# A change to a kernel

A Trainium2 kernel in Tile for eight cores. Each change is traced through the code before it is run; then its result is given, and at the end why.

## The inputs

From the reference program:

~~~python
kernel_name = 'mk_adj_resnorm_d2_adj_r2_dfb6c8'
~~~

The reference program's inputs, by name, type and shape, before any split over the cores:

~~~text
x: bfloat16 [128, 64, 384]
adj: bfloat16 [128, 64, 64]
L0_gnn_wq: bfloat16 [384, 384]
L0_gnn_bq: bfloat16 [384]
L0_gnn_wk: bfloat16 [384, 384]
L0_gnn_bk: bfloat16 [384]
L0_gnn_wv: bfloat16 [384, 384]
L0_gnn_bv: bfloat16 [384]
L0_gnn_wo: bfloat16 [384, 384]
L0_gnn_bo: bfloat16 [384]
L0_gnn_w1: bfloat16 [384, 1536]
L0_gnn_b1: bfloat16 [1536]
L0_gnn_w2: bfloat16 [1536, 384]
L0_gnn_b2: bfloat16 [384]
L0_gnn_alpha1: bfloat16 [384]
L0_gnn_gamma1: bfloat16 [384]
L0_gnn_alpha2: bfloat16 [384]
L0_gnn_gamma2: bfloat16 [384]
L1_gnn_Wl: bfloat16 [2, 384, 384]
L1_gnn_bl: bfloat16 [2, 384]
L1_gnn_Ws: bfloat16 [2, 384, 384]
L1_gnn_bs: bfloat16 [2, 384]
L1_gnn_Wr: bfloat16 [2, 384, 384]
L1_gnn_br: bfloat16 [2, 384]
L1_gnn_ln_w: bfloat16 [2, 384]
L1_gnn_ln_b: bfloat16 [2, 384]
~~~

## The kernel

This version passes the check below.

~~~python
import concourse.tile as tile
import concourse.bass as bass
from concourse import mybir
from concourse.libnrt import PhysicalAddress, get_dma_mask_from_physical, logical_to_physical_core_id
BF = mybir.dt.bfloat16
F32 = mybir.dt.float32
ACTF = mybir.ActivationFunctionType
ALU = mybir.AluOpType
AX = mybir.AxisListType
D = 384
NP = 4
SHARD = ("core_a", "core_b", "hbm")
def input_shard_spec():
    return {"x": (SHARD, None, None), "adj": (SHARD, None, None)}
SCHED = """
q0 v q0*9 z v a0 v a1 a0 q1*4 a1 a0 q1*2 a0 q1*2 a0 q1*2 a1 a2 a1 w*2 a2 a1 a0 w*2 m
a2 a3 a2 a1 a3 w*2 a2 w*2 f0*3 a2 f0*2 a3 f0*2 a3 f0*2 a3 f0*3 y0 a3 y0 y1 f1*4 y0 y1 f1*4 y1 f1*4
w*10 g00 y2 g01 g00*2 y2 g00 g01*2 g00 y2 g01 y3 g01 g02 g00 y3 g01 g02*2 g02 y3
"""
SCHED2 = """
g02 g03 g10 g03*2 g03 g02 g10*2 g03 g10 g11 g10 g03 g11*2 g11 g12 g11 g10 g12*2 g10 g12 g13 g12 g11 g13*2 g11 g13 g12 g13 g12 g13 g13
g00 g01 g02 g03 g10 g11 g12 g13 m
"""
def bc(ap, axis, n):
    a = ap.unsqueeze(axis)
    shape = list(a.shape)
    shape[axis] = n
    return a.to_broadcast(shape)
def kernel(tc: tile.TileContext, ins: dict, outs: list) -> None:
    nc = tc.nc
    out = outs[0].rearrange("b n d -> (b n) d")
    x = ins["x"].rearrange("b n d -> (b n) d")
    adj = ins["adj"]
    V, S, G, T = nc.vector, nc.scalar, nc.gpsimd, nc.tensor
    SC_ATT = 48 ** -0.5
    SC_GNN = 384 ** -0.5
    group = [list(range(8))]
    with tc.sbuf_pool(name="cst", bufs=1) as cst, tc.sbuf_pool(name="act", bufs=1) as act, tc.sbuf_pool(
        name="wk", bufs=2
    ) as wk, tc.psum_pool(name="ps", bufs=1) as ps:
        TAGS = {"m": 3, "s": 2, "t": 1, "o": 2}
        def P1(shape, dt, nm, tag="m"):
            return ps.tile(shape, dt, tag=tag, bufs=TAGS[tag], name=nm)
        NOSYNC = mybir.DependencyInfo(mybir.DependencyClass.NoSync, mybir.DependencyReason.DATA)
        x_sb = act.tile([128, 8, D], BF, name="x_sb")
        xr = x.rearrange("(t p) d -> p t d", p=128)
        nc.sync.dma_start(out=x_sb[:, 0:2, :], in_=xr[:, 0:2, :])
        rowsA = cst.tile([8, 128], BF, name="rowsA")
        V.memset(rowsA[:], 0.0)
        for nm, dst in (("L0_gnn_bq", rowsA[0:4]), ("L0_gnn_bk", rowsA[4:8])):
            nc.sync.dma_start(out=dst.rearrange("p (h c) -> p h c", h=2)[:, :, 0:48],
                              in_=ins[nm].rearrange("(p h c) -> p h c", h=2, c=48))
        nc.sync.dma_start(out=x_sb[:, 2:4, :], in_=xr[:, 2:4, :])
        def wload(nm, src, eng, kt=3, t=None):
            if t is None:
                t = cst.tile([128, kt, src.shape[1]], BF, name=nm)
            eng.dma_start(out=t[:, :, :], in_=src.rearrange("(k p) d -> p k d", p=128))
            return t
        rows = cst.tile([28, 128], BF, name="rows")
        V.memset(rows[0:4], 0.0)
        ident = cst.tile([128, 128], BF, name="ident")
        G.memset(ident[:], 0.0)
        G.affine_select(out=ident[:], in_=ident[:], compare_op=ALU.not_equal, fill=1.0, base=0,
                        pattern=[[-1, 128]], channel_multiplier=1)
        wqk_d = wk.tile([128, 2, 3, D], BF, name="wqk_d", tag="big", bufs=2)
        wq_d = wload("wq_d", ins["L0_gnn_wq"], nc.scalar, t=wqk_d[:, 0])
        wk_d = wload("wk_d", ins["L0_gnn_wk"], nc.scalar, t=wqk_d[:, 1])
        def vrow(eng, nm, r0, n):
            src = ins[nm] if isinstance(nm, str) else nm
            eng.dma_start(out=rows[r0:r0 + n], in_=src.rearrange("(r c) -> r c", c=128))
        for eng, nm, dst in ((nc.gpsimd, "L0_gnn_bv", rows[0:4]),):
            eng.dma_start(
                out=dst.rearrange("p (h c) -> p h c", h=2)[:, :, 0:48],
                in_=ins[nm].rearrange("(p h c) -> p h c", h=2, c=48),
            )
        for nm, r0, n in (("L0_gnn_b1", 4, 12), ("L0_gnn_alpha1", 16, 3), ("L0_gnn_gamma1", 19, 3),
                          (ins["L1_gnn_ln_w"][0], 22, 3), (ins["L1_gnn_ln_b"][0], 25, 3)):
            vrow(nc.gpsimd, nm, r0, n)
        wv_d = wload("wv_d", ins["L0_gnn_wv"], nc.sync)
        adjA = cst.tile([128, NP, 2, 64], BF, name="adjA")
        adjr = adj.rearrange("(q s) i j -> s i q j", s=2)
        for s in range(2):
            nc.sync.dma_start(out=adjA[s * 64:(s + 1) * 64].rearrange("p a g j -> p (a g) j"), in_=adjr[s])
        nc.sync.dma_start(out=x_sb[:, 4:8, :], in_=xr[:, 4:8, :])
        wo_p = cst.tile([128, 4, D], BF, name="wo_p")
        V.memset(wo_p[:], 0.0)
        wor = ins["L0_gnn_wo"].rearrange("(p h c) d -> h c p d", h=2, c=48)
        for hh in range(2):
            nc.sync.dma_start(out=wo_p[hh * 64:hh * 64 + 48], in_=wor[hh])
        def brow(nm, src):
            t = cst.tile([128, D], BF, name=nm)
            nc.sync.dma_start(out=t[:], in_=(src if isinstance(src, bass.AP) else src[:]).partition_broadcast(128))
            return t
        bo_r = brow("bo_r", ins["L0_gnn_bo"])
        al1_r = brow("al1_r", ins["L0_gnn_alpha1"])
        ga1_r = brow("ga1_r", ins["L0_gnn_gamma1"])
        b2_r = brow("b2_r", ins["L0_gnn_b2"])
        ga2_r = brow("ga2_r", ins["L0_gnn_gamma2"])
        w1 = wload("w1", ins["L0_gnn_w1"], nc.sync)
        wg_all = wk.tile([128, 6, 3, D], BF, name="wg_all", tag="big2", bufs=1)
        wg_raw = []
        for l in range(2):
            for ci, c in enumerate(("Wl", "Ws", "Wr")):
                wg_raw.append(wload(f"raw{c}{l}", ins[f"L1_gnn_{c}"][l], nc.sync, t=wg_all[:, l * 3 + ci]))
        w2 = wload("w2", ins["L0_gnn_w2"], nc.sync, kt=12)
        al2_r = brow("al2_r", ins["L0_gnn_alpha2"])
        blr = cst.tile([128, 2, D], BF, name="blr")
        bs_r = cst.tile([128, 2, D], BF, name="bs_r")
        for l in range(2):
            nc.sync.dma_start(out=blr[0:64, l, :], in_=ins["L1_gnn_bl"][l].partition_broadcast(64))
            nc.sync.dma_start(out=blr[64:128, l, :], in_=ins["L1_gnn_br"][l].partition_broadcast(64))
        for l in range(2):
            nc.sync.dma_start(out=bs_r[:, l, :], in_=ins["L1_gnn_bs"][l].partition_broadcast(128))
        lnw_r = brow("lnw_r", ins["L1_gnn_ln_w"][1])
        lnb_r = brow("lnb_r", ins["L1_gnn_ln_b"][1])
        wq_p = cst.tile([128, 3, 8, 64], BF, name="wq_p")
        wk_p = cst.tile([128, 3, 8, 64], BF, name="wk_p")
        V.memset(wq_p[:, :, :, 48:64], 0.0)
        V.memset(wk_p[:, :, :, 48:64], 0.0)
        neghalf = cst.tile([128, 8], F32, name="neghalf")
        V.memset(neghalf[:], -0.5)
        vbd = [cst.tile([128, 16, 2, 64], BF, name=f"vbd{i}") for i in range(2)]
        V.memset(vbd[0][:], 0.0)
        S.copy(out=wk_p[:, :, :, 0:48], in_=wk_d.rearrange("p k (h c) -> p k h c", c=48))
        V.tensor_copy(out=wq_p[:, :, :, 0:48], in_=wq_d.rearrange("p k (h c) -> p k h c", c=48))
        pv = cst.tile([128, 36], F32, name="pv")
        bqs = cst.tile([128, 4], F32, name="bqs")
        bvT = cst.tile([128, 4], BF, name="bvT")
        c_att = cst.tile([128, D], BF, name="c_att")
        BQ, BK, B1, AL1, GA1, LW, LB = 0, 4, 12, 24, 27, 30, 33
        def vecs():
            pa_ps = P1([128, 8], BF, "pa_ps", "o")
            T.transpose(pa_ps[:], rowsA[:], ident[0:8, 0:8])
            V.tensor_copy(out=pv[:, 0:8], in_=pa_ps[:])
            V.tensor_scalar(out=bqs[:], in0=pv[:, 0:4], scalar1=SC_ATT, scalar2=None, op0=ALU.mult)
            yield
            pv_ps = P1([128, 28], BF, "pv_ps", "o")
            T.transpose(pv_ps[:], rows[:], ident[0:28, 0:28])
            V.tensor_copy(out=pv[:, 8:36], in_=pv_ps[:])
            V.tensor_copy(out=bvT[:], in_=pv[:, 8:12])
            ca_ps = P1([128, D], F32, "ca_ps", "o")
            for hp in range(4):
                T.matmul(ca_ps[:], lhsT=bvT[:, hp:hp + 1].to_broadcast([128, 128]), rhs=wo_p[:, hp, :],
                         start=hp == 0, stop=hp == 3)
            V.tensor_tensor(out=c_att[:], in0=ca_ps[:], in1=bo_r[:], op=ALU.add)
            yield
        gb_r = cst.tile([128, D], BF, name="gb_r")
        G.tensor_tensor(out=gb_r[:], in0=ga1_r[:], in1=b2_r[:], op=ALU.add)
        def pow_rstd(v, n, nm):
            r = wk.tile([128, n], F32, name=nm + "r")
            G.tensor_tensor(out=r[:], in0=v[:], in1=neghalf[:, 0:n], op=ALU.pow)
            return r
        def rstd_of(var_ap, n, mulc, eps, nm):
            v = wk.tile([128, n], F32, name=nm + "v")
            V.tensor_scalar(out=v[:], in0=var_ap, scalar1=mulc, scalar2=eps, op0=ALU.mult, op1=ALU.add)
            return pow_rstd(v, n, nm)
        x1T = [act.tile([128, 3, 512], BF, name=f"x1T{c}") for c in range(2)]
        x1b = act.tile([128, 8, D], BF, name="x1b")
        st8 = {}
        warm = P1([128, 128], F32, "warm", "o")
        for i in range(26):
            T.matmul(warm[:], lhsT=ident[:], rhs=ident[:], start=True, stop=True)
        xTs, QKs = {}, {}
        def qkv(c):
            xT = wk.tile([128, 3, 512], BF, name="xT", bufs=2)
            xTs[c] = xT
            for p in range(2):
                xp = P1([128, 3, 256], BF, "xT_ps")
                for g in range(2):
                    for k in range(3):
                        T.transpose(xp[:, k, g * 128:(g + 1) * 128], x_sb[:, c * 4 + p * 2 + g, k * 128:(k + 1) * 128], ident[:])
                V.tensor_copy(out=xT[:, :, p * 256:(p + 1) * 256], in_=xp[:])
                yield
            QK = wk.tile([128, 2, 4, 512], BF, name="QK", tag="big", bufs=2)
            QKs[c] = QK
            QT, KT = QK[:, 0], QK[:, 1]
            for m in range(4):
                for (W, O, eng) in ((wq_p, QT, 0), (wk_p, KT, 1)):
                    qp = P1([128, 512], F32, "qk_ps")
                    for k in range(3):
                        T.matmul(qp[:], lhsT=W[:, k, 2 * m:2 * m + 2, :].rearrange("p h c -> p (h c)"), rhs=xT[:, k, :],
                                 start=k == 0, stop=k == 2)
                    if eng == 0:
                        S.activation(out=O[:, m, :], in_=qp[:], func=ACTF.Identity, bias=bqs[:, m:m + 1], scale=SC_ATT)
                    elif m % 2:
                        V.tensor_scalar(out=O[:, m, :], in0=qp[:], scalar1=pv[:, BK + m:BK + m + 1], scalar2=None, op0=ALU.add)
                    else:
                        S.activation(out=O[:, m, :], in_=qp[:], func=ACTF.Identity, bias=pv[:, BK + m:BK + m + 1])
                    yield
        def late():
            V.memset(vbd[1][:], 0.0)
            yield
        def attn(pr):
            c, pp = pr // 2, pr % 2
            t0 = pp * 256
            vb = vbd[pr % 2]
            for g in range(2):
                vp = P1([128, 384], F32, "v_ps")
                for s in range(2):
                    tk = t0 + g * 128 + s * 64
                    for k in range(3):
                        for hh in range(2):
                            T.matmul(
                                vp[hh * 64:(hh + 1) * 64, s * 192:(s + 1) * 192],
                                lhsT=xTs[c][:, k, tk:tk + 64],
                                rhs=wv_d[:, k, :].rearrange("p (a h c) -> p a h c", h=2, c=48)[:, :, hh, :],
                                start=k == 0, stop=k == 2)
                for hh in range(2):
                    S.copy(out=vb[hh * 64:(hh + 1) * 64, g * 8:(g + 1) * 8, hh, 0:48],
                           in_=vp[hh * 64:(hh + 1) * 64].rearrange("p (a c) -> p a c", c=48))
            sp = [P1([128, 8, 64], F32, f"s_ps{hh}", "s") for hh in range(2)]
            for g in range(2):
                for hp in range(4):
                    for s in range(2):
                        tk = t0 + g * 128 + s * 64
                        for hh in range(2):
                            T.matmul(
                                sp[hh][s * 64:(s + 1) * 64, g * 4 + hp, :],
                                lhsT=QKs[c][:, 0][hh * 64:hh * 64 + 48, hp, tk:tk + 64],
                                rhs=QKs[c][:, 1][hh * 64:hh * 64 + 48, hp, tk:tk + 64],
                                start=g == 0 and hp == 0, stop=False, skip_group_check=True)
            for hh in range(2):
                T.matmul(sp[hh][:].rearrange("p (g h) j -> p g h j", g=2), lhsT=ident[:], rhs=bc(adjA[:, pr], 2, 4),
                         start=False, stop=True, skip_group_check=True)
            mx = wk.tile([128, 2, 8], BF, name="mx")
            ee = wk.tile([128, 8, 2, 64], BF, name="ee")
            su = wk.tile([128, 16], F32, name="su")
            for hh in range(2):
                V.tensor_reduce(out=mx[:, hh, :], in_=sp[hh][:], axis=AX.X, op=ALU.max, negate=True)
            yield
            for hh in range(2):
                T.matmul(sp[hh][:], lhsT=ident[:], rhs=bc(mx[:, hh, :], 2, 64), start=False, stop=True, skip_group_check=True)
                st8["exp"] = S.activation(out=ee[:, :, hh, :], in_=sp[hh][:], func=ACTF.Exp)
            V.tensor_reduce(out=su[:], in_=ee[:].rearrange("p a h j -> p (a h) j"), axis=AX.X, op=ALU.add)
            rc = wk.tile([128, 16], BF, name="rc")
            with nc.allow_low_precision("bf16 softmax weights"):
                V.reciprocal(out=rc[:], in_=su[:])
            Pm = wk.tile([128, 16, 64], BF, name="Pm")
            eef = ee[:].rearrange("p a h j -> p (a h) j")
            V.tensor_tensor(out=Pm[:, 0:10], in0=eef[:, 0:10], in1=bc(rc[:, 0:10], 2, 64), op=ALU.mult)
            G.tensor_tensor(out=Pm[:, 10:16], in0=eef[:, 10:16], in1=bc(rc[:, 10:16], 2, 64), op=ALU.mult)
            yield
            ptp = P1([128, 8, 128], BF, "pt_ps", "t")
            for a in range(8):
                T.transpose(ptp[:, a, :], Pm[:, 2 * a:2 * a + 2].rearrange("p h j -> p (h j)"), ident[:])
            PT = wk.tile([128, 8, 128], BF, name="PT")
            V.tensor_copy(out=PT[:], in_=ptp[:])
            yield
            ssq = wk.tile([128, 2], F32, name="ssq")
            cTs = []
            r1s = []
            for g in range(2):
                t = pr * 2 + g
                cp = P1([128, 4, 128], F32, "c_ps", "o")
                for hp in range(4):
                    for s in range(2):
                        T.matmul(cp[:, hp, s * 64:(s + 1) * 64], lhsT=vb[:, g * 8 + s * 4 + hp].rearrange("p h c -> p (h c)"),
                                 rhs=PT[:, g * 4 + hp, s * 64:(s + 1) * 64], start=True, stop=True)
                cT = wk.tile([128, 4, 128], BF, name="cT", bufs=4)
                S.copy(out=cT[:], in_=cp[:])
                cTs.append(cT)
            yield
            for g in range(2):
                t = pr * 2 + g
                cT = cTs[g]
                xc = wk.tile([128, D], BF, name="xc", tag="p384", bufs=8)
                G.tensor_tensor(out=xc[:], in0=x_sb[:, t], in1=c_att[:], op=ALU.add)
                op_ = P1([128, D], F32, "o_ps", "o")
                for hp in range(4):
                    T.matmul(op_[:], lhsT=cT[:, hp, :], rhs=wo_p[:, hp, :], start=hp == 0, stop=hp == 3)
                r1 = wk.tile([128, D], BF, name="r1", tag="v384", bufs=14)
                V.tensor_tensor(out=r1[:], in0=op_[:], in1=xc[:], op=ALU.add)
                jk = wk.tile([128, D], BF, name="jk", tag="jk", bufs=1)
                S.activation(out=jk[:], in_=r1[:], func=ACTF.Square, accum_out=ssq[:, g:g + 1])
                r1s.append(r1)
            rs = rstd_of(ssq[:], 2, 1.0 / D, 1e-6, "rs1")
            xns = []
            for g in range(2):
                xn = wk.tile([128, D], BF, name="xn", tag="v384", bufs=14)
                V.tensor_scalar(out=xn[:], in0=r1s[g][:], scalar1=rs[:, g:g + 1], scalar2=None, op0=ALU.mult)
                xns.append(xn)
            yield
            xnp = P1([128, 3, 256], BF, "xn_ps", "t")
            for g in range(2):
                t = pr * 2 + g
                xn = xns[g]
                for k in range(3):
                    T.transpose(xnp[:, k, g * 128:(g + 1) * 128], xn[:, k * 128:(k + 1) * 128], ident[:])
                xa = wk.tile([128, D], BF, name="xa", tag="p384", bufs=8)
                G.tensor_tensor(out=xa[:], in0=xn[:], in1=al1_r[:], op=ALU.mult)
                G.tensor_tensor(out=x1b[:, t], in0=xa[:], in1=gb_r[:], op=ALU.add)
                G.tensor_tensor(out=x_sb[:, t], in0=x_sb[:, t], in1=ga2_r[:], op=ALU.add)
            for k in range(3):
                V.tensor_scalar(out=x1T[c][:, k, t0:t0 + 256], in0=xnp[:, k, :], scalar1=pv[:, AL1 + k:AL1 + k + 1],
                                scalar2=pv[:, GA1 + k:GA1 + k + 1], op0=ALU.mult, op1=ALU.add)
        def masks():
            m2 = cst.tile([128, 64], BF, name="m2")
            m3 = cst.tile([128, 64], BF, name="m3")
            id64 = cst.tile([128, 64], BF, name="id64")
            G.memset(m2[:], 1.0)
            G.memset(m3[:], 1.0)
            G.affine_select(out=m2[:], in_=m2[:], compare_op=ALU.is_gt, fill=0.0, base=0, pattern=[[-1, 64]], channel_multiplier=1)
            G.affine_select(out=m3[:], in_=m3[:], compare_op=ALU.is_gt, fill=0.0, base=64, pattern=[[1, 64]], channel_multiplier=-1)
            V.tensor_copy(out=m2[64:128], in_=m3[64:128])
            V.tensor_copy(out=id64[0:64], in_=ident[0:64, 0:64])
            V.tensor_copy(out=id64[64:128], in_=ident[64:128, 64:128])
            adjUL = cst.tile([128, NP * 2 * 2, 64], BF, name="adjUL")
            adjD = cst.tile([128, NP * 2, 64], BF, name="adjD")
            aT_ps = P1([128, NP, 2, 128], BF, "aT_ps")
            for p in range(NP):
                for g in range(2):
                    for c in range(2):
                        T.transpose(aT_ps[c * 64:(c + 1) * 64, p, g, :], adjA[:, p, g, :], ident[:])
            V.tensor_tensor(out=adjUL[:], in0=aT_ps[:].rearrange("p a g (s i) -> p (a g s) i", s=2), in1=bc(m2[:], 1, 16), op=ALU.mult)
            G.tensor_tensor(out=adjD[:], in0=adjA[:].rearrange("p a g j -> p (a g) j"), in1=bc(id64[:], 1, 8), op=ALU.mult)
            mk.update(adjUL=adjUL, adjD=adjD)
            yield
        mk = {}
        wT = [cst.tile([128, 3, D], BF, name=f"wT{i}") for i in range(6)]
        def gw():
            for i in range(6):
                for k in range(3):
                    wp = P1([128, 3, 128], BF, "w_ps")
                    for o in range(3):
                        T.transpose(wp[:, o, :], wg_raw[i][:, o, k * 128:(k + 1) * 128], ident[:])
                    (S.copy if k == 0 else V.tensor_copy)(out=wT[i][:, k, :], in_=wp[:].rearrange("p a b -> p (a b)"))
                    yield
        h0 = act.tile([128, 8, D], BF, name="h0")
        hT = [[wk.tile([128, 3, 256], BF, name=f"hT{l}_{p}", tag="hT", bufs=8) for p in range(NP)] for l in range(2)]
        fTs = {}
        def ff1(c):
            fT = wk.tile([128, 12, 512], BF, name="fT", tag="big", bufs=2)
            fTs[c] = fT
            for m in range(12):
                fp = P1([128, 512], F32, "f_ps")
                for k in range(3):
                    T.matmul(fp[:], lhsT=w1[:, k, m * 128:(m + 1) * 128], rhs=x1T[c][:, k, :], start=k == 0, stop=k == 2)
                st8["silu"] = S.activation(out=fT[:, m, :], in_=fp[:], func=ACTF.Silu, bias=pv[:, B1 + m:B1 + m + 1])
                tc.add_manual_dep(st8["silu"].ins, st8["exp"].ins.name, NOSYNC, reason="act table order")
                yield
        def ff2(pr):
            fT = fTs[pr // 2]
            ssq2 = wk.tile([128, 2], F32, name="ssq2")
            r2s = []
            for g in range(2):
                t = pr * 2 + g
                tk = (pr % 2) * 256 + g * 128
                f2 = P1([128, D], F32, "f2_ps", "o")
                for m in range(12):
                    T.matmul(f2[:], lhsT=fT[:, m, tk:tk + 128], rhs=w2[:, m, :], start=m == 0, stop=m == 11)
                r2 = wk.tile([128, D], BF, name="r2", tag="v384", bufs=14)
                V.tensor_tensor(out=r2[:], in0=f2[:], in1=x1b[:, t], op=ALU.add)
                jk = wk.tile([128, D], BF, name="jk2", tag="jk", bufs=1)
                S.activation(out=jk[:], in_=r2[:], func=ACTF.Square, accum_out=ssq2[:, g:g + 1])
                r2s.append(r2)
                if g == 0:
                    yield
            rs = rstd_of(ssq2[:], 2, 1.0 / D, 1e-6, "rs2")
            mv = wk.tile([128, 2, 2], F32, name="mv")
            ys = []
            for g in range(2):
                t = pr * 2 + g
                y = wk.tile([128, D], BF, name="y", tag="v384", bufs=14)
                V.scalar_tensor_tensor(out=y[:], in0=r2s[g][:], scalar=rs[:, g:g + 1], in1=al2_r[:], op0=ALU.mult, op1=ALU.mult)
                y2 = wk.tile([128, D], BF, name="y2", tag="v384", bufs=14)
                V.tensor_tensor(out=y2[:], in0=y[:], in1=x_sb[:, t], op=ALU.add)
                st = wk.tile([128, 6], F32, name="st", bufs=4)
                V.bn_stats(out=st[:], in_=y2[:])
                V.bn_aggr(out=mv[:, g, :], in_=st[:])
                ys.append(y2)
            rl = rstd_of(mv[:, :, 1], 2, 1.0, 1e-5, "rl")
            for g in range(2):
                t = pr * 2 + g
                V.tensor_scalar(out=h0[:, t], in0=ys[g][:], scalar1=mv[:, g, 0:1], scalar2=rl[:, g:g + 1],
                                op0=ALU.subtract, op1=ALU.mult)
            yield
            hp_ = P1([128, 3, 256], BF, "h_ps", "t")
            for g in range(2):
                t = pr * 2 + g
                for k in range(3):
                    T.transpose(hp_[:, k, g * 128:(g + 1) * 128], h0[:, t, k * 128:(k + 1) * 128], ident[:])
            V.tensor_copy(out=hT[0][pr][:], in_=hp_[:])
        outr = out.rearrange("(r t p) d -> t p r d", r=8, p=128)
        coll, falls = {}, []
        def gather(pr, fin, g0, g1):
            cc, recv = coll["cc"], coll["cc"].sems[pr + g0]
            cols = slice(g0 * D, g1 * D)
            fall = falls[pr]
            for arm in tc.SwitchCoreId([mybir.EngineType.Pool, mybir.EngineType.SP], n=128):
                r = arm.logical % 8
                if r:
                    dst = logical_to_physical_core_id(arm.logical - r)
                    cc.remote_dma(fall[:, r - 1, cols], fin[:].rearrange("p g d -> p (g d)")[:, cols], remote_sem=recv,
                                  pid=PhysicalAddress.from_phys(dst, node_id=arm.pa.node_id).pnc, routing_id=arm.pa.rid,
                                  dma_engine_mask=get_dma_mask_from_physical(arm.pa.phys, dst))
                else:
                    if pr == 0:
                        cc.wait_entry_barrier(synchronizes=[])
                    n = sum(get_dma_mask_from_physical(logical_to_physical_core_id(arm.logical + q), arm.pa.phys).bit_count()
                            for q in range(1, 8))
                    cc.wait_inc(recv, n, acquire=[fall[:, :, cols]])
                    for g in range(g0, g1):
                        nc.sync.dma_start(out=outr[pr * 2 + g][:, 0], in_=fin[:, g])
                    for g in range(g0, g1):
                        nc.sync.dma_start(out=outr[pr * 2 + g][:, 1:8], in_=fall[:, :, g * D:(g + 1) * D])
        def gnn(l, pr):
            Wl, Ws, Wr = wT[l * 3:(l + 1) * 3]
            h = hT[l][pr]
            up = P1([128, 2, 64], F32, "u_ps", "s")
            for k in range(3):
                for g in range(2):
                    for s in range(2):
                        tk = g * 128 + s * 64
                        T.matmul(up[s * 64:(s + 1) * 64, g, :], lhsT=h[:, k, tk:tk + 64], rhs=h[:, k, tk:tk + 64],
                                 start=k == 0 and g == 0, stop=k == 2, skip_group_check=True)
            nm = wk.tile([128, 2], F32, name="nm")
            V.tensor_reduce(out=nm[:], in_=up[:], axis=AX.X, op=ALU.max)
            nms = wk.tile([128, 2], F32, name="nms")
            V.tensor_scalar(out=nms[:], in0=nm[:], scalar1=-SC_GNN, scalar2=None, op0=ALU.mult)
            e = wk.tile([128, 2, 64], BF, name="e")
            z = wk.tile([128, 2], F32, name="z")
            for g in range(2):
                ei = S.activation(out=e[:, g, :], in_=up[:, g, :], func=ACTF.Exp, bias=nms[:, g:g + 1], scale=SC_GNN,
                                  accum_out=z[:, g:g + 1])
                tc.add_manual_dep(ei.ins, st8["silu"].ins.name, NOSYNC, reason="act table order")
            yield
            hlrs = []
            for g in range(2):
                tk = g * 128
                hlr = wk.tile([128, 2, D], BF, name="hlr", bufs=5)
                hlrs.append(hlr)
                for s in range(2):
                    lr = P1([128, D], F32, "lr_ps")
                    for k in range(3):
                        for ci, W in enumerate((Wl, Wr)):
                            T.matmul(lr[ci * 64:(ci + 1) * 64, :], lhsT=h[:, k, tk + s * 64:tk + s * 64 + 64], rhs=W[:, k, :],
                                     start=k == 0, stop=k == 2)
                    V.tensor_tensor(out=hlr[:, s, :], in0=lr[:], in1=blr[:, l, :], op=ALU.add)
                yield
            ep = P1([128, 2, 128], BF, "e_ps", "s")
            for g in range(2):
                for c in range(2):
                    T.transpose(ep[c * 64:(c + 1) * 64, g, :], e[:, g, :], ident[:])
            UL = wk.tile([128, 2, 128], BF, name="UL")
            V.tensor_tensor(out=UL[:], in0=ep[:],
                            in1=mk["adjUL"][:, pr * 4:pr * 4 + 4, :].rearrange("p (g s) i -> p g (s i)", g=2), op=ALU.mult)
            dl = wk.tile([128, 64], BF, name="dl", bufs=1)
            sd = wk.tile([128, 2], F32, name="sd")
            dg = wk.tile([128, 2], F32, name="dg")
            for g in range(2):
                V.scalar_tensor_tensor(out=dl[:], in0=e[:, g, :], scalar=1.0, in1=mk["adjD"][:, pr * 2 + g, :],
                                       op0=ALU.mult, op1=ALU.mult, accum_out=dg[:, g:g + 1])
            for g in range(2):
                V.scalar_tensor_tensor(out=dl[:], in0=e[:, g, :], scalar=1.0, in1=adjA[:, pr, g, :],
                                       op0=ALU.mult, op1=ALU.mult, accum_out=sd[:, g:g + 1])
            den = wk.tile([128, 2], F32, name="den")
            V.scalar_tensor_tensor(out=den[:], in0=z[:], scalar=1e-10, in1=sd[:], op0=ALU.mult, op1=ALU.add)
            den2 = wk.tile([128, 2], F32, name="den2")
            V.tensor_tensor(out=den2[:], in0=den[:], in1=den[:], op=ALU.mult)
            yield
            mv = wk.tile([128, 2, 2], F32, name="mvg")
            cs, rls = [], []
            last = l == 1 and pr == NP - 1
            for g in range(2):
                tk = g * 128
                hlr = hlrs[g]
                hs_ps = P1([128, D], F32, "hs_ps")
                T.matmul(hs_ps[:], lhsT=ident[:], rhs=bs_r[:, l, :], start=True, stop=False)
                for k in range(3):
                    T.matmul(hs_ps[:], lhsT=h[:, k, tk:tk + 128], rhs=Ws[:, k, :], start=False, stop=k == 2)
                hsd = wk.tile([128, D], BF, name="hsd", bufs=4)
                S.activation(out=hsd[:], in_=hs_ps[:], func=ACTF.Identity, scale=dg[:, g:g + 1])
                cx = P1([128, D], F32, "cx_ps", "o")
                T.matmul(cx[:], lhsT=ident[:], rhs=hsd[:], start=True, stop=False, skip_group_check=True)
                for s in range(2):
                    T.matmul(cx[s * 64:(s + 1) * 64, :], lhsT=UL[:, g, s * 64:(s + 1) * 64], rhs=hlr[:, s, :],
                             start=False, stop=True, skip_group_check=True)
                st = wk.tile([128, 6], F32, name="stg", bufs=4)
                V.bn_stats(out=st[:], in_=cx[:])
                V.bn_aggr(out=mv[:, g, :], in_=st[:])
                cs.append(cx)
                if last:
                    vv = wk.tile([128, 1], F32, name="vv1")
                    V.scalar_tensor_tensor(out=vv[:], in0=den2[:, g:g + 1], scalar=1e-12, in1=mv[:, g, 1:2], op0=ALU.mult, op1=ALU.add)
                    rls.append(pow_rstd(vv, 1, "rl1"))
            if last:
                yield
                fin = wk.tile([128, 2, D], BF, name="fin", bufs=2)
                for g in range(2):
                    t = pr * 2 + g
                    t1 = wk.tile([128, D], BF, name="t1", tag="p384", bufs=8)
                    V.scalar_tensor_tensor(out=t1[:], in0=cs[g][:], scalar=mv[:, g, 0:1], in1=lnw_r[:], op0=ALU.subtract, op1=ALU.mult)
                    t2 = wk.tile([128, D], BF, name="t2", tag="p384", bufs=8)
                    V.scalar_tensor_tensor(out=t2[:], in0=t1[:], scalar=rls[g][:], in1=lnb_r[:], op0=ALU.mult, op1=ALU.add)
                    y = wk.tile([128, D], BF, name="yf", tag="v384", bufs=14)
                    V.scalar_tensor_tensor(out=y[:], in0=t2[:], scalar=0.0, in1=h0[:, t], op0=ALU.max, op1=ALU.add)
                    st = wk.tile([128, 6], F32, name="stf", bufs=4)
                    V.bn_stats(out=st[:], in_=y[:])
                    mf = wk.tile([128, 2], F32, name="mf1")
                    V.bn_aggr(out=mf[:], in_=st[:])
                    rf = rstd_of(mf[:, 1:2], 1, 1.0, 1e-5, "rf1")
                    V.tensor_scalar(out=fin[:, g], in0=y[:], scalar1=mf[:, 0:1], scalar2=rf[:], op0=ALU.subtract, op1=ALU.mult)
                yield
                for g in range(2):
                    gather(pr, fin, g, g + 1)
                return
            vv = wk.tile([128, 2], F32, name="vv")
            V.scalar_tensor_tensor(out=vv[:], in0=den2[:], scalar=1e-12, in1=mv[:, :, 1], op0=ALU.mult, op1=ALU.add)
            rl = pow_rstd(vv, 2, "rlg")
            nmr = wk.tile([128, 2], F32, name="nmr")
            V.scalar_tensor_tensor(out=nmr[:], in0=mv[:, :, 0], scalar=-1.0, in1=rl[:], op0=ALU.mult, op1=ALU.mult)
            ns = []
            for g in range(2):
                n_ = wk.tile([128, D], BF, name="n_", tag="v384", bufs=14)
                S.activation(out=n_[:], in_=cs[g][:], func=ACTF.Identity, scale=rl[:, g:g + 1], bias=nmr[:, g:g + 1])
                ns.append(n_)
            yield
            if l == 0:
                np_ = P1([128, 3, 256], BF, "n_ps", "t")
                for g in range(2):
                    for k in range(3):
                        T.transpose(np_[:, k, g * 128:(g + 1) * 128], ns[g][:, k * 128:(k + 1) * 128], ident[:])
                for k in range(3):
                    S.activation(out=hT[1][pr][:, k, :], in_=np_[:, k, :], func=ACTF.Relu,
                                 scale=pv[:, LW + k:LW + k + 1], bias=pv[:, LB + k:LB + k + 1])
                return
            E = G
            mf = wk.tile([128, 2, 2], F32, name="mvf")
            ys = []
            for g in range(2):
                t = pr * 2 + g
                q1 = wk.tile([128, D], BF, name="q1", tag="p384", bufs=8)
                E.tensor_tensor(out=q1[:], in0=ns[g][:], in1=lnw_r[:], op=ALU.mult)
                q2 = wk.tile([128, D], BF, name="q2", tag="p384", bufs=8)
                E.tensor_tensor(out=q2[:], in0=q1[:], in1=lnb_r[:], op=ALU.add)
                y = wk.tile([128, D], BF, name="yf", tag="v384", bufs=14)
                V.scalar_tensor_tensor(out=y[:], in0=q2[:], scalar=0.0, in1=h0[:, t], op0=ALU.max, op1=ALU.add)
                st = wk.tile([128, 6], F32, name="stf", bufs=4)
                V.bn_stats(out=st[:], in_=y[:])
                V.bn_aggr(out=mf[:, g, :], in_=st[:])
                ys.append(y)
            rf = rstd_of(mf[:, :, 1], 2, 1.0, 1e-5, "rlf")
            fin = wk.tile([128, 2, D], BF, name="fin", bufs=2)
            for g in range(2):
                V.tensor_scalar(out=fin[:, g], in0=ys[g][:], scalar1=mf[:, g, 0:1], scalar2=rf[:, g:g + 1],
                                op0=ALU.subtract, op1=ALU.mult)
            yield
            gather(pr, fin, 0, 2)
        gens = {"w": gw(), "m": masks(), "v": vecs(), "z": late()}
        for c in range(2):
            gens[f"q{c}"] = qkv(c)
            gens[f"f{c}"] = ff1(c)
        for p in range(NP):
            gens[f"a{p}"] = attn(p)
            gens[f"y{p}"] = ff2(p)
            for l in range(2):
                gens[f"g{l}{p}"] = gnn(l, p)
        def drive(sched):
            for tok in sched.split():
                n, _, k = tok.partition("*")
                for _ in range(int(k or 1)):
                    next(gens[n], None)
        drive(SCHED)
        for p, (tag, bufs) in enumerate((("big", 2), ("big", 2), ("big2", 1), ("fall", 1))):
            falls.append(wk.tile([128, 7, 2 * D], BF, name=f"fall{p}", tag=tag, bufs=bufs))
        with tc.collective(replica_groups=group, shared_outs=[f[:] for f in falls], sems=NP + 1) as cc:
            coll["cc"] = cc
            drive(SCHED2)
        for g_ in gens.values():
            assert next(g_, 0) == 0
~~~

## The check

Each version is built for the chip and then run in the instruction-level simulator with its race detector on. The run must end, and the outputs must be finite and agree with the reference within bounds. A version can fail by a data race, a semaphore race, a deadlock, NaN or inf, wrong values, a read of memory that it has not written, or a refusal by the build. The simulator fills memory that was never written with NaN and refuses most reads of bytes that still belong to an earlier tile. Tile gives a tile its slot at its first write; tiles of one tag take their slots in the order in which the code first writes them, while other ready work may be reordered; a deadlock over slots is found when the kernel is built. The race detector takes semaphore waits and drains, with what follows from them, as order. Queue order serves between TensorE's matmuls and transposes, except in the row-tile case below; on another engine it does not order a compute instruction's write after an earlier compute instruction's read, whatever the distance. It also counts as data races, when nothing orders them, two engines on one PSUM bank and 32-partition quadrant, reads included; two matmuls from different row tiles of one tiling mode into one bank and quadrant; and two Pool instructions in which different Q7 cores both read or both write the same 16 partitions, the cores being counted from each operand's start partition. A wait on an engine's compute instruction covers its earlier compute instructions. Most reads of SBUF or PSUM bytes last written under another tensor's name are refused, padding included.

## Change 1, to the kernel above

~~~diff
--- before.py
+++ after.py
@@ -560,11 +560,13 @@
                 n, _, k = tok.partition("*")
                 for _ in range(int(k or 1)):
                     next(gens[n], None)
-        drive(SCHED)
+        with tc.manual_schedule(engines={mybir.EngineType.PE}):
+            drive(SCHED)
         for p, (tag, bufs) in enumerate((("big", 2), ("big", 2), ("big2", 1), ("fall", 1))):
             falls.append(wk.tile([128, 7, 2 * D], BF, name=f"fall{p}", tag=tag, bufs=bufs))
         with tc.collective(replica_groups=group, shared_outs=[f[:] for f in falls], sems=NP + 1) as cc:
             coll["cc"] = cc
-            drive(SCHED2)
+            with tc.manual_schedule(engines={mybir.EngineType.PE}):
+                drive(SCHED2)
         for g_ in gens.values():
             assert next(g_, 0) == 0
~~~

### Trace

1. Hunk, first part: `drive(SCHED)` is wrapped in `tc.manual_schedule(engines={mybir.EngineType.PE})`. It touches the order of the TensorE instructions traced from `SCHED`, and through it the PSUM tags `m` (3), `s` (2), `t` (1), `o` (2). No shape, index or semaphore number changes. Second part: the same wrapper goes around `drive(SCHED2)` inside `tc.collective`. Tiles and operands are unchanged.

2. The implementation of `manual_schedule` is not printed. Its name and its engine set indicate that the PE stream is kept as the code writes it, while VectorE, ScalarE and Pool are still scheduled freely. Dependencies, slot waits and semaphores remain Tile's.

3. New data hazards. Could a fixed PE order drop a wait? Tile records accesses per tile and emits waits from them; ordering one engine does not remove an access. The Trainium skill's PSUM page says that matmuls start and complete in program order, so PE-to-PE order still holds. Nothing racy appears here.

4. Slots. What used to depend on PE reordering? A tile takes its slot at its first write, and a slot frees only after every accessor of the earlier tile. If one of those accessors is a PE instruction written later than PE's own first write of the next tile, and the tag has no spare buffer, a fixed PE order closes a cycle. Tiles with an accessor after a `yield` that is a PE instruction or waits for one are therefore the ones to examine.

5. Tag `o`: `cp`, `op_`, `f2`, `pa_ps`, `pv_ps`, `ca_ps` are all filled by PE and read within one segment. `cx` in the `last` branch stays live over a `yield`, but afterwards only `V.scalar_tensor_tensor(out=t1...)` reads it. Its inputs are `mv`, `rls` and `lnw_r`, with no later PE work. This tag closes.

6. Tags `m` and `t`: `qp`, `vp`, `lr`, `hs_ps`, `fp`, `wp`, `xp`, `aT_ps` and `ptp`, `xnp`, `hp_`, `np_` are evacuated in the segment that fills them, by engines that need no later PE instruction on that tile. These close as well.

7. Tag `s`: `sp = [P1([128, 8, 64], F32, f"s_ps{hh}", "s") for hh in range(2)]` takes two tiles per `attn`, and `TAGS` gives `"s": 2`. The first segment writes both with QK and adjacency matmuls, reads them for `mx`, and reaches `yield`. The second segment has `T.matmul(sp[hh][:], lhsT=ident[:], rhs=bc(mx[:, hh, :], 2, 64), start=False, ...)` and then the `Exp`. So both slots stay held until two PE matmuls of segment 2 and the two exps have run.

8. Running `SCHED` by hand: `q0`, `v`, `q0*9`, `z`, `v`, `a0`, `v`, `a1`, `a0`. The first `a0` runs segment 1: slots 0 and 1 of `s` go to pair 0. `v` issues the `ca_ps` matmuls on tag `o`. `a1` then runs segment 1 of pair 1: its `vp` matmuls on tag `m`, followed by the first write of its own `s_ps0`, the third tile of tag `s`. Only the next `a0` issues the `mx` matmuls of pair 0.

9. Does anything free a slot before that? Pair 0's `s_ps0` has as accessors the QK matmuls, the adjacency matmul, the `mx` reduce, the `mx` matmul and the exp. The last two lie in segment 2. In fixed PE order, pair 1's QK matmul stands ahead of pair 0's `mx` matmul. The former needs the slot; the slot needs pair 0's exp; the exp needs the `mx` matmul; that one stands behind the blocked matmul. The cycle closes with no spare buffer.

10. Without the wrapper, pair 0's `mx` matmul is ready work once the reduce is done, and may be placed before pair 1's blocked QK matmul. First writes in tag `s` still come in code order, and pair 0's `mx` matmuls and exps wait for nothing of pair 1, so the free schedule has no such cycle. That explains why the preceding version builds.

11. `SCHED2`: `up` and `ep` of `gnn` are each filled and read within one segment, so the second wrapper adds no such cycle. Builder behaviour of the wrapper inside `tc.collective` is not printed. The fault in `SCHED` comes earlier anyway.

12. Weighing: the cycle on tag `s` is certain if PE follows code order, and is found while scheduling at the build, before any data fault. The remaining doubt is the unprinted semantics of `manual_schedule`. The forecast is a deadlock over PSUM slots.

Verdict before the run: it deadlocks (chance of passing: 6 in 100).

### Result

The version deadlocked.

~~~text
concourse.bass_interp.DeadlockException: Deadlock detected!
Tile s_ps0_412 (needed by I-414, InstMatmult from kernel.py::217) is waiting for a slot of tag 's' of pool 'ps' (bufs=2); all of that tag's slots are held by s_ps0_341, s_ps1_342.
If the tiles on a line above must be live at the same time, raise bufs= for their tag or give some of them another tag.
Core 0, ins I-415, InstMatmult from kernel.py::217 deadlocked waiting for instruction I-414, InstMatmult from kernel.py::217 to start in instruction I-415
Core 0, ins I-416, InstMatmult from kernel.py::217 deadlocked waiting for instruction I-415, InstMatmult from kernel.py::217 to start in instruction I-416
Core 0, ins I-419, InstMatmult from kernel.py::217 deadlocked waiting for instruction I-414, InstMatmult from kernels/tile_own_f
~~~

## Trying a fix

Steps 8 and 9 found it: `s_ps0_412`, first written by I-414, is pair 1's; `s_ps0_341` and `s_ps1_342` are pair 0's. The first wrapper sets it off. Segment 2 of `a0` must precede `a1`; reordering `SCHED` keeps the wrapper and `bufs=2`. The message's end is cut.

~~~diff
--- before.py
+++ after.py
@@ -14,5 +14,5 @@
     return {"x": (SHARD, None, None), "adj": (SHARD, None, None)}
 SCHED = """
-q0 v q0*9 z v a0 v a1 a0 q1*4 a1 a0 q1*2 a0 q1*2 a0 q1*2 a1 a2 a1 w*2 a2 a1 a0 w*2 m
+q0 v q0*9 z v a0 v a0 a1 q1*4 a1 a0 q1*2 a0 q1*2 a0 q1*2 a1 a2 a1 w*2 a2 a1 a0 w*2 m
 a2 a3 a2 a1 a3 w*2 a2 w*2 f0*3 a2 f0*2 a3 f0*2 a3 f0*2 a3 f0*3 y0 a3 y0 y1 f1*4 y0 y1 f1*4 y1 f1*4
 w*10 g00 y2 g01 g00*2 y2 g00 g01*2 g00 y2 g01 y3 g01 g02 g00 y3 g01 g02*2 g02 y3
~~~

Pair 0's `mx` matmuls and exps now precede pair 1's first write in tag `s`. Later, `a2` begins after segment 2 of `a1`, and `a3` after that of `a2`. Tags `hlr`, `e`, `UL`, `Pm`, `cT` and `v384` also stay within their counts in code order, and no tile is added. The remaining risk is the unprinted behaviour of the wrapper inside `tc.collective`, which the first deadlock may have hidden. Chance of passing: 85 in 100.

The patched version passed the check.

The run confirms that the reordered `SCHED` and the unchanged `SCHED2` build and run with PE order fixed, the latter's wrapper inside `tc.collective` included; the patched version was not run on a chip. The patch cures the fault for the check: both `drive` calls keep the wrapper and tag `s` keeps two buffers. It gives up the written overlap in which pair 1's first matmuls stand before pair 0's `mx` matmuls.

## Why change 1 failed

The rule that decides is that a slot stays held until every accessor of its tile is done. Before the change the same order stood in `SCHED`, but PE was free to place pair 0's `mx` matmuls, once ready, ahead of pair 1's blocked QK matmul. That freedom protected these lines, and the first wrapper took it away.

On a chip. The build stops while the instructions are being ordered, so no program exists and nothing reaches a chip.

The trace in hindsight. The forecast before change 1 was right. Steps 7 to 9 decided it.

Step 8 is false in a side remark: "`v` issues the `ca_ps` matmuls on tag `o`", placed after the first `a0`. `vecs` has two yields; its second call, the `v` before the first `a0`, issues `pv_ps` and `ca_ps`. The third `v`, after that `a0`, issues nothing. The cycle does not depend on it.

Step 5 also errs in a detail: it lists `rls` among the inputs of the `t1` instruction, which reads `cs[g]`, `mv` and `lnw_r`; `rls` goes into `t2`. The conclusion on tag `o` is not affected.

Step 2 inferred `manual_schedule` from its name; the message fits that reading. Step 11's conclusion on `SCHED2` is borne out: the patched version keeps the printed `SCHED2` and its wrapper, and it passes.

To carry over. When a change fixes one engine's order over interleaved generators, list each pool tile that has an accessor after a `yield` which is an instruction of this engine or waits for one. When the tag has no spare buffer, check that no first write that needs the tile's slot, made by this engine or waited for by it, stands ahead of that later instruction.
